# A change to a kernel

A Trainium2 kernel in Tile for eight cores. Each change is traced through the code before it is run; then its result is given, and at the end why.

## The inputs

From the reference program:

~~~python
kernel_name = 'mk_adaln_d1_jaxref_r8_2581e8'
~~~

The reference program's inputs, by name, type and shape, before any split over the cores:

~~~text
L0_attn_x: bfloat16 [16, 512, 128]
L0_attn_Wq: bfloat16 [128, 128]
L0_attn_bq: bfloat16 [128]
L0_attn_Wk: bfloat16 [128, 128]
L0_attn_bk: bfloat16 [128]
L0_attn_Wv: bfloat16 [128, 128]
L0_attn_bv: bfloat16 [128]
L0_attn_Wo: bfloat16 [128, 128]
L0_attn_bo: bfloat16 [128]
L0_attn_ln_g: bfloat16 [128]
L0_attn_ln_b: bfloat16 [128]
L0_ffn_router_w: bfloat16 [128, 8]
L0_ffn_w_in: bfloat16 [8, 128, 128]
L0_ffn_b_in: bfloat16 [8, 128]
L0_ffn_w_out: bfloat16 [8, 128, 128]
L0_ffn_b_out: bfloat16 [8, 128]
L0_c: bfloat16 [16, 128]
L0_wmod: bfloat16 [128, 768]
~~~

## The kernel

This version passes the check below. Lines that stand in the diff are not repeated here, as marked.

~~~python
import concourse.bass as bass
import concourse.tile as tile
from concourse import mybir
from concourse.libnrt import (
    PhysicalAddress,
    get_dma_mask_from_physical,
    logical_to_physical_core_id,
)
F32 = mybir.dt.float32
BF16 = mybir.dt.bfloat16
ACT = mybir.ActivationFunctionType
ALU = mybir.AluOpType
AX = mybir.AxisListType
ENG = mybir.EngineType
N_CORES = 8
S = 2
P = 128
J = 4
JH = 2
C = 128
H = 16
D = 8
E = 8
T = J * P
EPS = 1e-5
def input_shard_spec():
    mesh = ("core_a", "core_b", "hbm")
    return {"L0_attn_x": (mesh, None, None), "L0_c": (mesh, None)}
def kernel(tc, ins, outs):
    nc = tc.nc
    out = outs[0]
    pe, act, dve, pool_e, sp = nc.tensor, nc.scalar, nc.vector, nc.gpsimd, nc.sync
    with (
# ... lines 34 to 47 stand in the diff
        w_out = sb.tile([P, E, C], BF16, name="w_out")
# ... lines 49 to 113 stand in the diff
            for j in range(J):
                dve.bn_stats(out=st[:, j, :], in_=x_sb[:, s, j, :])
            for j in range(J):
# ... lines 117 to 142 stand in the diff
                          start=part == 0, stop=part == 1)
        modc = sb.tile([P, 5, S], F32, name="modc")
# ... lines 145 to 158 stand in the diff
            dve.tensor_scalar(out=gs[:], in0=ga_c, scalar1=0.0, scalar2=2.0, op0=ALU.is_ge, op1=ALU.mult)
# ... lines 160 to 190 stand in the diff
                              rhs=wmod[:, 5 * C :], start=part == 0, stop=part == 1)
            sgn = sb.tile([P, S, C], F32, name="sgn")
            dve.tensor_scalar(out=sgn[:], in0=gb_ps[:], scalar1=0.0, scalar2=0.5, op0=ALU.is_ge, op1=ALU.subtract)
            grow = sb.tile([P, S, C], F32, name="grow")
            act.activation(out=grow[:], in_=gb_ps[:], func=ACT.Abs, scale=2.0)
            dve.scalar_tensor_tensor(out=grow[:], in0=grow[:], scalar=0.5, in1=sgn[:], op0=ALU.max, op1=ALU.mult)
            wo_s = sb.tile([P, S, E, C], BF16, name="wo_s")
            for s in range(S):
# ... lines 199 to 358 stand in the diff
        dst = out.rearrange("(r s) (p h j) c -> s h p r j c", s=S, h=2, j=JH)
        pieces = [(s, h) for s in range(S) for h in range(2)]
        with tc.collective(replica_groups=[list(range(N_CORES))], shared_outs=[land[:]], sems=len(pieces)) as cc:
            for arm in tc.SwitchCoreId([ENG.Pool, ENG.SP], n=128):
                me = arm.logical % N_CORES
                if me == 0:
                    cc.wait_entry_barrier(synchronizes=[])
                    for i, (s, h) in enumerate(pieces):
                        total = 0
                        for r in range(1, N_CORES):
                            src_phys = logical_to_physical_core_id(arm.logical + r)
                            total += bin(get_dma_mask_from_physical(src_phys, arm.pa.phys)).count("1")
                        sp.dma_start(out=dst[s, h][:, 0], in_=y_sb[s][h][:])
                        zone = land[:, 1:, s, h * JH : (h + 1) * JH, :]
                        cc.wait_inc(cc.sems[i], total, acquire=[zone])
                        sp.dma_start(out=dst[s, h][:, 1:], in_=zone)
                else:
                    root = PhysicalAddress.from_phys(logical_to_physical_core_id(arm.logical - me))
                    mask_e = get_dma_mask_from_physical(arm.pa.phys, root.phys)
                    for i, (s, h) in enumerate(pieces):
                        cc.remote_dma(land[:, me, s, h * JH : (h + 1) * JH, :], y_sb[s][h][:],
                                      remote_sem=cc.sems[i], pid=root.pnc, routing_id=root.rid,
                                      dma_engine_mask=mask_e)
~~~

## The check

Each version is built for the chip and then run in the instruction-level simulator with its race detector on. The run must end, and the outputs must be finite and agree with the reference within bounds. A version can fail by a data race, a semaphore race, a deadlock, NaN or inf, wrong values, a read of memory that it has not written, or a refusal by the build. The simulator fills memory that was never written with NaN and refuses most reads of bytes that still belong to an earlier tile. Tile gives a tile its slot at its first write; tiles of one tag take their slots in the order in which the code first writes them, while other ready work may be reordered; a deadlock over slots is found when the kernel is built.

## Change 1, to the kernel above

~~~diff
--- before.py
+++ after.py
@@ -34,14 +34,15 @@
         tc.tile_pool(name="sb", bufs=1) as sb,
         tc.tile_pool(name="work", bufs=2) as wk,
         tc.tile_pool(name="hbuf", bufs=4) as hb,
-        tc.psum_pool(name="ps", bufs=8) as ps,
+        tc.psum_pool(name="ps", bufs=1) as ps,
     ):
-        def bank(name, shape=(P, 512), dt=F32):
-            return ps.tile(list(shape), dt, name=name, tag="bank")
+        def bank(s, i, name, shape=(P, 512), dt=F32):
+            return ps.tile(list(shape), dt, name=name, tag=f"bank{s}{i}")
         act.preload_act_table_set("natural_log_exp_and_others")
         x_sb = sb.tile([P, S, J, C], BF16, name="x_sb")
         wnat = sb.tile([P, 4, C], BF16, name="wnat")
-        rows = sb.tile([16, C], BF16, name="rows")
+        colb = sb.tile([P, 16], BF16, name="colb")
+        cT = sb.tile([P, S], BF16, name="cT")
         wmod = sb.tile([P, 6 * C], BF16, name="wmod")
         rw = sb.tile([P, E], BF16, name="rw")
         w_in = sb.tile([P, E, C], BF16, name="w_in")
@@ -49,65 +50,66 @@
         b_out = sb.tile([E, C], BF16, name="b_out")
         land = sb.tile([P, N_CORES, S, J, C], BF16, name="land")
         x_in = ins["L0_attn_x"]
-        def row(n):
-            return ins[n].rearrange("(o c) -> o c", o=1)
+        def col(n):
+            return ins[n].rearrange("(c o) -> c o", o=1)
+        act.dma_start(out=cT[:], in_=ins["L0_c"].rearrange("s c -> c s"))
         sp.dma_start(out=x_sb[:, 0], in_=x_in[0].rearrange("(p j) c -> p j c", j=J))
-        act.dma_start(out=rows[8:10, :], in_=ins["L0_c"][:, :])
-        sp.dma_start(out=rows[0:8, :], in_=ins["L0_ffn_b_in"][:, :])
-        act.dma_start(out=rows[10:11, :], in_=row("L0_attn_ln_g"))
-        sp.dma_start(out=rows[11:12, :], in_=row("L0_attn_ln_b"))
-        act.dma_start(out=rows[12:13, :], in_=row("L0_attn_bq"))
-        sp.dma_start(out=rows[13:14, :], in_=row("L0_attn_bv"))
-        act.dma_start(out=rows[14:15, :], in_=row("L0_attn_bo"))
+        act.dma_start(out=wmod[:], in_=ins["L0_wmod"][:, :])
         sp.dma_start(out=wnat[:, 0, :], in_=ins["L0_attn_Wk"][:, :])
-        act.dma_start(out=wmod[:], in_=ins["L0_wmod"][:, :])
+        sp.dma_start(out=wnat[:, 1, :], in_=ins["L0_attn_Wq"][:, :])
         sp.dma_start(out=x_sb[:, 1], in_=x_in[1].rearrange("(p j) c -> p j c", j=J))
-        act.dma_start(out=wnat[:, 1, :], in_=ins["L0_attn_Wq"][:, :])
         sp.dma_start(out=wnat[:, 2, :], in_=ins["L0_attn_Wv"][:, :])
-        act.dma_start(out=wnat[:, 3, :], in_=ins["L0_attn_Wo"][:, :])
+        sp.dma_start(out=colb[:, 12:13], in_=col("L0_attn_bq"))
+        sp.dma_start(out=colb[:, 13:14], in_=col("L0_attn_bv"))
+        sp.dma_start(out=wnat[:, 3, :], in_=ins["L0_attn_Wo"][:, :])
+        sp.dma_start(out=colb[:, 10:11], in_=col("L0_attn_ln_g"))
+        sp.dma_start(out=colb[:, 11:12], in_=col("L0_attn_ln_b"))
+        sp.dma_start(out=colb[:, 14:15], in_=col("L0_attn_bo"))
+        sp.dma_start(out=w_out[:], in_=ins["L0_ffn_w_out"].rearrange("e h d -> h e d"))
         sp.dma_start(out=w_in[:], in_=ins["L0_ffn_w_in"].rearrange("e d h -> d e h"))
         sp.dma_start(out=rw[:], in_=ins["L0_ffn_router_w"][:, :])
-        act.dma_start(out=w_out[:], in_=ins["L0_ffn_w_out"].rearrange("e h d -> h e d"))
+        sp.dma_start(out=colb[:, 0:8], in_=ins["L0_ffn_b_in"].rearrange("e h -> h e"))
         sp.dma_start(out=b_out[:], in_=ins["L0_ffn_b_out"][:, :])
         ci = sb.tile([P, 2, P], BF16, name="ci")
         cmat, ident = ci[:, 0, :], ci[:, 1, :]
-        pool_e.memset(ident, 1.0)
+        eps = sb.tile([P, 1], F32, name="eps")
+        inv_c = sb.tile([P, P], BF16, name="inv_c")
+        headones = sb.tile([P, H], BF16, name="headones")
+        spread = sb.tile([P, J, H, D], BF16, name="spread")
+        dve.memset(ident, 1.0)
+        dve.memset(eps[:], EPS)
+        dve.memset(headones[:], 1.0)
+        dve.memset(spread[:], 1.0)
+        dve.memset(inv_c[:], 1.0 / C)
+        nqm, gates, vs = [], [], []
+        for s in range(S):
+            nqm.append(sb.tile([P, P], BF16, name=f"nqm{s}"))
+            dve.memset(nqm[s][:, J * H :], 0.0)
+            vs.append(sb.tile([P, J, C + 1], BF16, name=f"v{s}"))
+            dve.memset(vs[s][:, :, C : C + 1], 1.0)
+        inv_blk = sb.tile([P, J, P], BF16, name="inv_blk")
+        dve.memset(inv_blk[:], 0.0)
+        for j in range(J):
+            dve.memset(inv_blk[:, j, 32 * j : 32 * j + 32], 1.0 / C)
+        hsel = sb.tile([P, J, 2, J, H], BF16, name="hsel")
+        dve.memset(hsel[:], 0.0)
+        zeros = sb.tile([P, P], BF16, name="zeros")
+        dve.memset(zeros[:], 0.0)
+        for s in range(S):
+            gates.append(sb.tile([P, J, P], BF16, name=f"gates{s}"))
+            dve.memset(gates[s][:], 0.0)
+        bo_s = sb.tile([P, S, C], BF16, name="bo_s")
+        dve.memset(bo_s[:], 0.0)
         pool_e.affine_select(out=ident, in_=ident, pattern=[[-1, P]], compare_op=ALU.is_equal,
                              fill=0.0, base=0, channel_multiplier=1)
-        eps = sb.tile([P, 1], F32, name="eps")
-        pool_e.memset(eps[:], EPS)
-        headones = sb.tile([P, H], BF16, name="headones")
-        pool_e.memset(headones[:], 1.0)
         pool_e.affine_select(out=headones[:], in_=headones[:], pattern=[[-D, H]], compare_op=ALU.is_ge,
                              fill=0.0, base=0, channel_multiplier=1)
         pool_e.affine_select(out=headones[:], in_=headones[:], pattern=[[D, H]], compare_op=ALU.is_ge,
                              fill=0.0, base=D - 1, channel_multiplier=-1)
-        mask = sb.tile([P, H, D], BF16, name="mask")
-        pool_e.tensor_copy(out=mask[:], in_=headones[:].unsqueeze(2).to_broadcast([P, H, D]))
-        maskf = mask[:].rearrange("p h d -> p (h d)")
-        spread = sb.tile([P, J, H, D], BF16, name="spread")
-        pool_e.memset(spread[:], 1.0)
-        pool_e.affine_select(out=spread[:], in_=spread[:], pattern=[[-H, J], [-1, H], [0, D]],
-                             compare_op=ALU.is_equal, fill=0.0, base=0, channel_multiplier=1)
-        nqm, gates, vs = [], [], []
-        for s in range(S):
-            nqm.append(sb.tile([P, P], BF16, name=f"nqm{s}"))
-            pool_e.memset(nqm[s][:, J * H :], 0.0)
-            vs.append(sb.tile([P, J, C + 1], BF16, name=f"v{s}"))
-            pool_e.memset(vs[s][:, :, C : C + 1], 1.0)
-        inv_c = sb.tile([P, P], BF16, name="inv_c")
-        pool_e.memset(inv_c[:], 1.0 / C)
-        pool_e.tensor_tensor(out=cmat, in0=ident, in1=inv_c[:], op=ALU.subtract)
-        zeros = sb.tile([P, P], BF16, name="zeros")
-        pool_e.memset(zeros[:], 0.0)
-        for s in range(S):
-            gates.append(sb.tile([P, J, P], BF16, name=f"gates{s}"))
-            pool_e.memset(gates[s][:], 0.0)
-        bo_s = sb.tile([P, S, C], BF16, name="bo_s")
-        pool_e.memset(bo_s[:], 0.0)
         ident4 = ident.unsqueeze(1).to_broadcast([P, J, P])
         xn = [sb.tile([P, J, C], BF16, name=f"xn{s}") for s in range(S)]
-        def norm1(s):
+        ln1 = [None] * S
+        def stats1(s):
             st = wk.tile([P, J, 6], F32, name="st")
             mv = wk.tile([P, J, 2], F32, name="mv")
             rstd = wk.tile([P, J], F32, name="rstd")
@@ -117,26 +119,23 @@
                 dve.bn_aggr(out=mv[:, j, :], in_=st[:, j, :])
             act.activation(out=rstd[:], in_=mv[:, :, 1], func=ACT.Ln, bias=eps[:])
             act.activation(out=rstd[:], in_=rstd[:], func=ACT.Exp, scale=-0.5)
-            for j in range(J):
-                dve.tensor_scalar(out=xn[s][:, j, :], in0=x_sb[:, s, j, :], scalar1=mv[:, j, 0:1],
-                                  scalar2=rstd[:, j : j + 1], op0=ALU.subtract, op1=ALU.mult)
-        norm1(0)
-        col_ps = bank("col_ps", (P, 16), BF16)
-        pe.transpose(col_ps[:, 0:15], rows[0:15, :], ident[0:15, 0:15])
-        cols = sb.tile([P, 16], F32, name="cols")
-        dve.tensor_copy(out=cols[:, 0:15], in_=col_ps[:, 0:15])
-        b_in_c, c_c, g_c, lb_c, bq_c = cols[:, 0:8], cols[:, 8:10], cols[:, 10:11], cols[:, 11:12], cols[:, 12:13]
+            ln1[s] = (mv, rstd)
+        def norm1(s, j, eng):
+            mv, rstd = ln1[s]
+            eng.tensor_scalar(out=xn[s][:, j, :], in0=x_sb[:, s, j, :], scalar1=mv[:, j, 0:1],
+                              scalar2=rstd[:, j : j + 1], op0=ALU.subtract, op1=ALU.mult)
+        stats1(0)
         cm = sb.tile([P, S], F32, name="cm")
-        dve.tensor_scalar(out=cm[:], in0=c_c, scalar1=-80.0, scalar2=None, op0=ALU.max)
+        dve.tensor_scalar(out=cm[:], in0=cT[:], scalar1=-80.0, scalar2=None, op0=ALU.max)
         act.activation(out=cm[:], in_=cm[:], func=ACT.Exp, scale=-1.0)
         dve.tensor_scalar(out=cm[:], in0=cm[:], scalar1=1.0, scalar2=None, op0=ALU.add)
         dve.reciprocal(out=cm[:], in_=cm[:])
         sil = sb.tile([P, S], F32, name="sil")
-        dve.tensor_tensor(out=sil[:], in0=cm[:], in1=c_c, op=ALU.mult)
+        dve.tensor_tensor(out=sil[:], in0=cm[:], in1=cT[:], op=ALU.mult)
         sc = sb.tile([P, 2, S], BF16, name="sc")
         dve.tensor_copy(out=sc[:, 0, :], in_=sil[:])
         dve.tensor_tensor(out=sc[:, 1, :], in0=sil[:], in1=sc[:, 0, :], op=ALU.subtract)
-        mod_ps = bank("mod_ps", (P, 5, S))
+        mod_ps = bank(1, 3, "mod_ps", (P, 5, S))
         for blk in range(5):
             for part in range(2):
                 pe.matmul(mod_ps[:, blk, :], lhsT=wmod[:, blk * C : (blk + 1) * C], rhs=sc[:, part, :],
@@ -145,14 +144,34 @@
         dve.tensor_copy(out=modc[:], in_=mod_ps[:])
         dve.tensor_scalar(out=modc[:, 1::3, :], in0=modc[:, 1::3, :], scalar1=1.0, scalar2=None, op0=ALU.add)
         sa_c, ca_c, ga_c, sb_c, cb_c = (modc[:, i, :] for i in range(5))
-        wT_ps = bank("wT_ps", (P, 4, C), BF16)
+        for j in range(J):
+            norm1(0, j, pool_e if j == 3 else dve)
+        wT_ps = bank(1, 2, "wT_ps", (P, 4, C), BF16)
         for i in range(3):
             pe.transpose(wT_ps[:, i, :], wnat[:, i, :], ident)
         wT = sb.tile([P, 4, C], BF16, name="wT")
         act.copy(out=wT[:, 0:3, :], in_=wT_ps[:, 0:3, :])
         WK, WQ, WV, WO = (wT[:, i, :] for i in range(4))
-        norm1(1)
-        def late_prep():
+        cols = sb.tile([P, 16], F32, name="cols")
+        dve.tensor_copy(out=cols[:, 10:15], in_=colb[:, 10:15])
+        g_c, lb_c, bq_c = cols[:, 10:11], cols[:, 11:12], cols[:, 12:13]
+        stats1(1)
+        for j in range(J):
+            norm1(1, j, pool_e if j >= 2 else dve)
+        pool_e.affine_select(out=spread[:], in_=spread[:], pattern=[[-H, J], [-1, H], [0, D]],
+                             compare_op=ALU.is_equal, fill=0.0, base=0, channel_multiplier=1)
+        mask = sb.tile([P, H, D], BF16, name="mask")
+        pool_e.tensor_copy(out=mask[:], in_=headones[:].unsqueeze(2).to_broadcast([P, H, D]))
+        maskf = mask[:].rearrange("p h d -> p (h d)")
+        for j in range(J):
+            pool_e.tensor_copy(out=hsel[:, j, :, j, :], in_=headones[:].unsqueeze(1).to_broadcast([P, 2, H]))
+        pool_e.tensor_tensor(out=cmat, in0=ident, in1=inv_c[:], op=ALU.subtract)
+        bv_ps = bank(1, 1, "bv_ps", (P, C))
+        pe.matmul(bv_ps[:], lhsT=colb[:, 13:14].to_broadcast([P, P]), rhs=ident, start=True, stop=True)
+        bvm = sb.tile([P, C], F32, name="bvm")
+        dve.tensor_tensor(out=bvm[:], in0=maskf, in1=bv_ps[:], op=ALU.mult)
+        prep = {}
+        def prep_wo():
             gt = sb.tile([P, S], F32, name="gt")
             dve.scalar_tensor_tensor(out=gt[:], in0=ga_c, scalar=-1.0, in1=ga_c, op0=ALU.mult, op1=ALU.max)
             gs = sb.tile([P, S], F32, name="gs")
@@ -160,31 +179,42 @@
             dve.tensor_scalar(out=gt[:], in0=gt[:], scalar1=0.25, scalar2=None, op0=ALU.max)
             gac = sb.tile([P, S], F32, name="gac")
             dve.scalar_tensor_tensor(out=gac[:], in0=gs[:], scalar=-1.0, in1=gt[:], op0=ALU.add, op1=ALU.mult)
-            pe.transpose(wT_ps[:, 3, :], wnat[:, 3, :], ident)
-            act.copy(out=WO, in_=wT_ps[:, 3, :])
+            prep["gac"] = gac
             wog = sb.tile([P, S, C], BF16, name="wog")
             wo2 = sb.tile([P, S, 2, C], BF16, name="wo2")
-            wo2_ps = bank("wo2_ps", (P, S, 2, C))
+            rhsM = sb.tile([P, S, 3, C], BF16, name="rhsM")
+            wo2_ps = bank(1, 0, "wo2_ps", (P, S, 2, C))
             for s in range(S):
                 pool_e.tensor_scalar(out=wog[:, s, :], in0=wnat[:, 3, :], scalar1=gac[:, s : s + 1], scalar2=None,
                                      op0=ALU.mult)
+                pool_e.tensor_copy(out=rhsM[:, s, 0, :], in_=cmat)
                 pe.matmul(wo2_ps[:, s].rearrange("p a c -> p (a c)"), lhsT=wog[:, s, :],
                           rhs=ci[:].rearrange("p a c -> p (a c)"), start=True, stop=True)
             act.activation(out=wo2[:], in_=wo2_ps[:], func=ACT.Copy, scale=g_c)
-            lb_bf = sb.tile([P, 1], BF16, name="lb_bf")
-            dve.tensor_copy(out=lb_bf[:], in_=lb_c)
-            bp_ps = bank("bp_ps", (P, 1))
-            pe.matmul(bp_ps[:], lhsT=WO, rhs=lb_bf[:], start=True, stop=True)
+            wo3_ps = bank(1, 1, "wo3_ps", (P, S, 2, C))
+            pe.matmul(wo3_ps[:].rearrange("p s a c -> p (s a c)"), lhsT=cmat,
+                      rhs=wo2[:].rearrange("p s a c -> p (s a c)"), start=True, stop=True)
+            act.copy(out=rhsM[:, :, 1:3, :], in_=wo3_ps[:])
+            prep["rhsM"] = rhsM
+        def prep_x():
+            gac = prep["gac"]
+            woT_ps = bank(1, 2, "woT_ps", (P, C), BF16)
+            pe.transpose(woT_ps[:], wnat[:, 3, :], ident)
+            act.copy(out=WO, in_=woT_ps[:])
+            bp_ps = bank(1, 3, "bp_ps", (P, 1))
+            pe.matmul(bp_ps[:], lhsT=WO, rhs=colb[:, 11:12], start=True, stop=True)
             bp = sb.tile([P, S], F32, name="bp")
             dve.scalar_tensor_tensor(out=bp[:], in0=cols[:, 14:15].to_broadcast([P, S]), scalar=bp_ps[:], in1=gac[:],
                                      op0=ALU.add, op1=ALU.mult)
-            xbT = sb.tile([P, S, J, P], BF16, name="xbT")
-            for s in range(S):
-                xt_ps = bank("xt_ps", (P, J, P), BF16)
-                for j in range(J):
-                    pe.transpose(xt_ps[:, j, :], x_sb[:, s, j, :], ident)
-                dve.tensor_scalar(out=xbT[:, s], in0=xt_ps[:], scalar1=bp[:, s : s + 1], scalar2=None, op0=ALU.add)
-            gb_ps = bank("gb_ps", (P, S, C))
+            prep["bp"] = bp
+            prep["xbT"] = sb.tile([P, S, J, P], BF16, name="xbT")
+        def prep_xbT(s):
+            xt_ps = bank(s, 3, "xt_ps", (P, J, P), BF16)
+            for j in range(J):
+                pe.transpose(xt_ps[:, j, :], x_sb[:, s, j, :], ident)
+            act.activation(out=prep["xbT"][:, s], in_=xt_ps[:], func=ACT.Identity, bias=prep["bp"][:, s : s + 1])
+        def prep_ffn():
+            gb_ps = bank(1, 1, "gb_ps", (P, S, C))
             for s in range(S):
                 for part in range(2):
                     pe.matmul(gb_ps[:, s, :], lhsT=sc[:, part, s : s + 1].to_broadcast([P, P]),
@@ -199,160 +229,212 @@
                 pool_e.tensor_tensor(out=wo_s[:, s], in0=w_out[:],
                                      in1=grow[:, s : s + 1, :].to_broadcast([P, E, C]), op=ALU.mult)
                 pool_e.tensor_tensor(out=bo_s[0:E, s, :], in0=b_out[:], in1=grow[0:E, s, :], op=ALU.mult)
+            prep["wo_s"] = wo_s
             sbb = sb.tile([P, S], BF16, name="sbb")
             dve.tensor_copy(out=sbb[:], in_=sb_c)
-            bi_ps = bank("bi_ps", (P, E, S))
+            bi_ps = bank(1, 2, "bi_ps", (P, E, S))
             for e in range(E):
                 pe.matmul(bi_ps[:, e, :], lhsT=w_in[:, e, :], rhs=sbb[:], start=True, stop=True)
             b_in_s = sb.tile([P, E, S], F32, name="b_in_s")
-            dve.tensor_tensor(out=b_in_s[:], in0=bi_ps[:], in1=b_in_c.unsqueeze(2).to_broadcast([P, E, S]), op=ALU.add)
-            return wo2, xbT, wo_s, sbb, b_in_s
-        bv_ps = bank("bv_ps", (P, C))
-        pe.matmul(bv_ps[:], lhsT=ident[0:15, 13:14].to_broadcast([15, P]), rhs=rows[0:15, :], start=True, stop=True)
-        bvm = sb.tile([P, C], F32, name="bvm")
-        dve.tensor_tensor(out=bvm[:], in0=maskf, in1=bv_ps[:], op=ALU.mult)
-        onT = [sb.tile([P, J, P], BF16, name=f"onT{s}") for s in range(S)]
+            dve.tensor_tensor(out=b_in_s[:], in0=bi_ps[:], in1=colb[:, 0:8].unsqueeze(2).to_broadcast([P, E, S]), op=ALU.add)
+            prep["sbb"], prep["b_in_s"] = sbb, b_in_s
+        eqr = [sb.tile([P, J, P], BF16, name=f"eqr{s}") for s in range(S)]
+        mst = [sb.tile([P, 3, C], BF16, name=f"mst{s}") for s in range(S)]
         h2T = [sb.tile([P, J, P], BF16, name=f"h2T{s}") for s in range(S)]
+        gT = [sb.tile([P, J, P], BF16, name=f"gT{s}") for s in range(S)]
+        g_sb = [sb.tile([P, E, T], BF16, name=f"g_sb{s}") for s in range(S)]
         y_sb = [[sb.tile([P, JH, C], BF16, name=f"y{s}_{h}") for h in range(2)] for s in range(S)]
-        hT = [None] * S
-        eqT = [None] * S
-        ek = [None] * S
-        def qkv(s):
-            t_ps = bank("t_ps", (P, J, P), BF16)
+        n_ps_gates = [3, 0]
+        lasts = [None] * S
+        def flat(ap):
+            return ap.rearrange("p j t -> p (j t)")
+        def rstd_rows(s, cen_ps, i_var, i_r):
+            sq = wk.tile([P, J, P], BF16, name="sq")
+            act.activation(out=flat(sq[:]), in_=cen_ps[:], func=ACT.Square)
+            var_ps = bank(s, i_var, "var_ps", (P, P))
+            for j in range(J):
+                pe.matmul(var_ps[:], lhsT=inv_blk[:, j, :], rhs=sq[:, j, :], start=j == 0, stop=j == J - 1)
+            yield
+            lv = wk.tile([P, P], F32, name="lv")
+            act.activation(out=lv[:], in_=var_ps[:], func=ACT.Ln, bias=eps[:])
+            r = wk.tile([P, P], BF16, name="r")
+            act.activation(out=r[:], in_=lv[:], func=ACT.Exp, scale=-0.5)
+            r_ps = bank(s, i_r, "r_ps", (P, J, P))
+            for j in range(J):
+                pe.matmul(r_ps[:, j, :], lhsT=ident[:, 32 * j : 32 * j + 1].to_broadcast([P, P]), rhs=r[:],
+                          start=True, stop=True)
+            yield r_ps
+        def chain(s):
+            t_ps = bank(s, 0, "t_ps", (P, J, P), BF16)
             for j in range(J):
                 pe.transpose(t_ps[:, j, :], xn[s][:, j, :], ident)
-            hT[s] = wk.tile([P, J, P], BF16, name="hT")
-            act.activation(out=hT[s][:], in_=t_ps[:], func=ACT.Identity, bias=sa_c[:, s : s + 1], scale=ca_c[:, s : s + 1])
-            kT_ps = bank("kT_ps")
-            pe.matmul(kT_ps[:], lhsT=WK, rhs=hT[s][:], start=True, stop=True)
+            hT = wk.tile([P, J, P], BF16, name="hT")
+            act.activation(out=hT[:], in_=t_ps[:], func=ACT.Identity, bias=sa_c[:, s : s + 1], scale=ca_c[:, s : s + 1])
+            yield
+            q_ps = bank(s, 2, "q_ps")
+            pe.matmul(q_ps[:], lhsT=colb[:, 12:13].to_broadcast([P, P]), rhs=ident4, start=True, stop=False)
+            kT_ps = bank(s, 1, "kT_ps")
+            pe.matmul(kT_ps[:], lhsT=WK, rhs=hT[:], start=True, stop=True)
+            for j in range(J):
+                pe.matmul(q_ps[:, j * C : (j + 1) * C], lhsT=hT[:, j, :], rhs=WQ, start=False, stop=j == J - 1)
             nkm = wk.tile([P, 1], BF16, name="nkm")
             dve.tensor_reduce(out=nkm[:], in_=kT_ps[:], axis=AX.X, op=ALU.max, negate=True)
-            q_ps = bank("q_ps")
-            pe.matmul(q_ps[:], lhsT=ident[0:15, 12:13].to_broadcast([15, P]),
-                      rhs=rows[0:15, :].unsqueeze(1).to_broadcast([15, J, C]), start=True, stop=False)
-            for j in range(J):
-                pe.matmul(q_ps[:, j * C : (j + 1) * C], lhsT=hT[s][:, j, :], rhs=WQ, start=False, stop=j == J - 1)
             dve.tensor_reduce(out=nqm[s][:, 0 : J * H], in_=q_ps[:].rearrange("p (g d) -> p g d", d=D), axis=AX.X,
                               op=ALU.max, negate=True)
-            v_ps = bank("v_ps")
-            for j in range(J):
-                pe.matmul(v_ps[:, j * C : (j + 1) * C], lhsT=hT[s][:, j, :], rhs=WV, start=True, stop=True)
+            v_ps = bank(s, 3, "v_ps")
+            for j in range(J):
+                pe.matmul(v_ps[:, j * C : (j + 1) * C], lhsT=hT[:, j, :], rhs=WV, start=True, stop=True)
             act.copy(out=vs[s][:, :, 0:C], in_=v_ps[:].rearrange("p (j c) -> p j c", j=J))
-            k_ps = bank("k_ps")
-            pe.matmul(k_ps[:], lhsT=nkm[:].to_broadcast([P, P]), rhs=ident4, start=True, stop=False)
-            for j in range(J):
-                pe.matmul(k_ps[:, j * C : (j + 1) * C], lhsT=hT[s][:, j, :], rhs=WK, start=False, stop=j == J - 1)
-            ek[s] = wk.tile([P, J, C], BF16, name="ek")
-            act.activation(out=ek[s][:], in_=k_ps[:], func=ACT.Exp)
-            qT_ps = bank("qT_ps")
-            pe.matmul(qT_ps[:], lhsT=WQ, rhs=hT[s][:], start=True, stop=False)
-            nqT_ps = bank("nqT_ps", (P, P), BF16)
+            yield
+            k_ps = bank(s, 0, "k_ps")
+            pe.matmul(k_ps[:], lhsT=zeros[:], rhs=ident4, start=True, stop=False)
+            for j in range(J):
+                pe.matmul(k_ps[:, j * C : (j + 1) * C], lhsT=hT[:, j, :], rhs=WK, start=False, stop=False)
+            pe.matmul(k_ps[:], lhsT=nkm[:].to_broadcast([P, P]), rhs=ident4, start=False, stop=True)
+            ek = wk.tile([P, J, C], BF16, name="ek")
+            act.activation(out=ek[:], in_=k_ps[:], func=ACT.Exp)
+            qT_ps = bank(s, 1, "qT_ps")
+            pe.matmul(qT_ps[:], lhsT=WQ, rhs=hT[:], start=True, stop=False)
+            nqT_ps = bank(s, 2, "nqT_ps", (P, P), BF16)
             pe.transpose(nqT_ps[:], nqm[s][:], ident)
             nqT = wk.tile([P, P], BF16, name="nqT")
             dve.tensor_copy(out=nqT[:], in_=nqT_ps[:])
             for j in range(J):
                 pe.matmul(qT_ps[:, j * P : (j + 1) * P], lhsT=spread[:, j].rearrange("k h d -> k (h d)"), rhs=nqT[:],
                           start=False, stop=j == J - 1)
-            eqT[s] = wk.tile([P, J, P], BF16, name="eqT")
-            act.activation(out=eqT[s][:], in_=qT_ps[:], func=ACT.Exp, bias=bq_c)
-        def rstd_rows(cen_ps, name):
-            sq = wk.tile([P, T], BF16, name="sq")
-            act.activation(out=sq[:], in_=cen_ps[:], func=ACT.Square)
-            var_ps = bank("var_ps")
-            pe.matmul(var_ps[:], lhsT=inv_c[:], rhs=sq[:], start=True, stop=True)
-            r = wk.tile([P, T], F32, name="r")
-            act.activation(out=r[:], in_=var_ps[:], func=ACT.Ln, bias=eps[:])
-            act.activation(out=r[:], in_=r[:], func=ACT.Exp, scale=-0.5)
-            return r
-        def attend(s):
-            st_ps = bank("st_ps", (P, C + 1))
-            for j in range(J):
-                pe.matmul(st_ps[:], lhsT=ek[s][:, j, :], rhs=vs[s][:, j, :], start=j == 0, stop=j == J - 1)
+            yield
+            eqT = wk.tile([P, J, P], BF16, name="eqT")
+            act.activation(out=eqT[:], in_=qT_ps[:], func=ACT.Exp, bias=bq_c)
+            st_ps = bank(s, 3, "st_ps", (P, C + 1))
+            for j in range(J):
+                pe.matmul(st_ps[:], lhsT=ek[:, j, :], rhs=vs[s][:, j, :], start=j == 0, stop=j == J - 1)
             rk = wk.tile([P, 1], F32, name="rk")
             dve.reciprocal(out=rk[:], in_=st_ps[:, C : C + 1])
             stt = wk.tile([P, C], F32, name="stt")
             dve.scalar_tensor_tensor(out=stt[:], in0=st_ps[:, 0:C], scalar=rk[:], in1=maskf, op0=ALU.mult, op1=ALU.mult)
             state = wk.tile([P, C], BF16, name="state")
             dve.tensor_tensor(out=state[:], in0=stt[:], in1=bvm[:], op=ALU.add)
-            den_ps = bank("den_ps")
-            pe.matmul(den_ps[:], lhsT=maskf, rhs=eqT[s][:], start=True, stop=True)
-            rden = wk.tile([P, T], F32, name="rden")
-            act.activation(out=rden[:], in_=den_ps[:], func=ACT.Ln)
-            act.activation(out=rden[:], in_=rden[:], func=ACT.Exp, scale=-1.0)
-            o_ps = bank("o_ps")
-            pe.matmul(o_ps[:], lhsT=state[:], rhs=eqT[s][:], start=True, stop=True)
-            oT = wk.tile([P, T], BF16, name="oT")
-            dve.tensor_tensor(out=oT[:], in0=o_ps[:], in1=rden[:], op=ALU.mult)
-            oc_ps = bank("oc_ps")
-            pe.matmul(oc_ps[:], lhsT=cmat, rhs=oT[:], start=True, stop=True)
-            r = rstd_rows(oc_ps, "o")
-            dve.tensor_tensor(out=onT[s][:].rearrange("p j t -> p (j t)"), in0=oc_ps[:], in1=r[:], op=ALU.mult)
-        def route(s):
-            xc_ps = bank("xc_ps")
-            pe.matmul(xc_ps[:], lhsT=cmat, rhs=xbT[:, s], start=True, stop=False)
-            pe.matmul(xc_ps[:], lhsT=wo2[:, s, 0, :], rhs=onT[s][:], start=False, stop=True)
-            r = rstd_rows(xc_ps, "x")
-            dve.scalar_tensor_tensor(out=h2T[s][:].rearrange("p j t -> p (j t)"), in0=xc_ps[:], scalar=cb_c[:, s : s + 1],
-                                     in1=r[:], op0=ALU.mult, op1=ALU.mult)
-            l_ps = bank("l_ps", (P, J, E))
-            pe.matmul(l_ps[:], lhsT=sbb[:, s : s + 1].to_broadcast([P, P]),
+            yield
+            den_ps = bank(s, 2, "den_ps", (P, P))
+            for j in range(J):
+                pe.matmul(den_ps[:], lhsT=hsel[:, j].rearrange("p a j h -> p (a j h)"), rhs=eqT[:, j, :],
+                          start=j == 0, stop=j == J - 1)
+            ld = wk.tile([P, P], F32, name="ld")
+            act.activation(out=ld[:], in_=den_ps[:], func=ACT.Ln)
+            rd = wk.tile([P, P], BF16, name="rd")
+            act.activation(out=rd[:], in_=ld[:], func=ACT.Exp, scale=-1.0)
+            sT_ps = bank(s, 3, "sT_ps", (P, C), BF16)
+            pe.transpose(sT_ps[:], state[:], ident)
+            sT = wk.tile([P, C], BF16, name="sT")
+            dve.tensor_copy(out=sT[:], in_=sT_ps[:])
+            yield
+            rd_ps = bank(s, 0, "rd_ps", (P, J, P))
+            for j in range(J):
+                pe.matmul(rd_ps[:, j, :], lhsT=spread[:, j].rearrange("k h d -> k (h d)"), rhs=rd[:], start=True, stop=True)
+            m_ps = bank(s, 1, "m_ps", (P, 3 * C))
+            pe.matmul(m_ps[:], lhsT=sT[:], rhs=prep["rhsM"][:, s].rearrange("p a c -> p (a c)"), start=True, stop=True)
+            act.copy(out=mst[s][:].rearrange("p a c -> p (a c)"), in_=m_ps[:])
+            eqn = wk.tile([P, J, P], BF16, name="eqn")
+            dve.tensor_tensor(out=eqn[:], in0=eqT[:], in1=rd_ps[:], op=ALU.mult)
+            yield
+            oc_ps = bank(s, 2, "oc_ps")
+            pe.matmul(oc_ps[:], lhsT=mst[s][:, 0, :], rhs=eqn[:], start=True, stop=True)
+            for r_ps in rstd_rows(s, oc_ps, 3, 0):
+                yield
+            dve.tensor_tensor(out=eqr[s][:], in0=eqn[:], in1=r_ps[:], op=ALU.mult)
+            xc_ps = bank(s, 1, "xc_ps")
+            pe.matmul(xc_ps[:], lhsT=cmat, rhs=prep["xbT"][:, s], start=True, stop=False)
+            pe.matmul(xc_ps[:], lhsT=mst[s][:, 1, :], rhs=eqr[s][:], start=False, stop=True)
+            yield
+            first = True
+            for r_ps in rstd_rows(s, xc_ps, 3, 0):
+                if first:
+                    xc = wk.tile([P, J, P], BF16, name="xc")
+                    act.activation(out=flat(xc[:]), in_=xc_ps[:], func=ACT.Copy, scale=cb_c[:, s : s + 1])
+                    first = False
+                yield
+            dve.tensor_tensor(out=h2T[s][:], in0=xc[:], in1=r_ps[:], op=ALU.mult)
+            l_ps = bank(s, 2, "l_ps", (P, J, E))
+            pe.matmul(l_ps[:], lhsT=prep["sbb"][:, s : s + 1].to_broadcast([P, P]),
                       rhs=rw[:].unsqueeze(1).to_broadcast([P, J, E]), start=True, stop=False)
             for j in range(J):
                 pe.matmul(l_ps[:, j, :], lhsT=h2T[s][:, j, :], rhs=rw[:], start=False, stop=j == J - 1)
+            yield
             top = wk.tile([P, J, 8], F32, name="top")
             for j in range(J):
                 dve.max(out=top[:, j, :], in_=l_ps[:, j, :])
             d = wk.tile([P, J, E], F32, name="d")
             dve.tensor_tensor(out=d[:], in0=l_ps[:], in1=top[:, :, 0:1].to_broadcast([P, J, E]), op=ALU.subtract)
+            ex = wk.tile([P, J, E], F32, name="ex")
+            lasts[s] = act.activation(out=ex[:], in_=d[:], func=ACT.Exp)
             sel = wk.tile([P, J, E], F32, name="sel")
             dve.tensor_tensor(out=sel[:], in0=l_ps[:], in1=top[:, :, 1:2].to_broadcast([P, J, E]), op=ALU.is_ge)
-            ex = wk.tile([P, J, E], F32, name="ex")
-            last = act.activation(out=ex[:], in_=d[:], func=ACT.Exp)
+            yield
             sm = wk.tile([P, J], F32, name="sm")
             dve.tensor_reduce(out=sm[:], in_=ex[:], axis=AX.X, op=ALU.add)
+            dve.tensor_tensor(out=sel[:], in0=sel[:], in1=ex[:], op=ALU.mult)
             rs = wk.tile([P, J], F32, name="rs")
             dve.reciprocal(out=rs[:], in_=sm[:])
-            dve.tensor_tensor(out=sel[:], in0=sel[:], in1=ex[:], op=ALU.mult)
             dve.tensor_tensor(out=gates[s][:, :, 0:E], in0=sel[:], in1=rs[:].unsqueeze(2).to_broadcast([P, J, E]),
                               op=ALU.mult)
-            return last
-        first_gelu = []
+            gT_ps = bank(s, 2, "gT_ps", (P, J, P), BF16)
+            for j in range(J):
+                pe.transpose(gT_ps[:, j, :], gates[s][:, j, :], ident)
+            dve.tensor_copy(out=gT[s][:], in_=gT_ps[:])
+            for e in range(n_ps_gates[s], E):
+                sp.dma_start(out=g_sb[s][:, e, :], in_=flat(gT[s][e : e + 1]).unsqueeze(1).to_broadcast([1, P, T]))
+            yield
+        gelus = []
         def moe(s):
-            gT_ps = bank("gT_ps", (P, J, P), BF16)
-            for j in range(J):
-                pe.transpose(gT_ps[:, j, :], gates[s][:, j, :], ident)
-            gT = wk.tile([P, J, P], BF16, name="gT")
-            dve.tensor_copy(out=gT[:], in_=gT_ps[:])
-            y_ps = bank("y_ps", (P, J, C))
+            xbT, wo_s, b_in_s = prep["xbT"], prep["wo_s"], prep["b_in_s"]
+            y_ps = bank(s, 3, "y_ps", (P, J, C))
             pe.matmul(y_ps[:], lhsT=zeros[:], rhs=ident4, start=True, stop=False)
             for j in range(J):
                 pe.matmul(y_ps[:, j, :], lhsT=xbT[:, s, j, :], rhs=ident, start=False, stop=False)
-                pe.matmul(y_ps[:, j, :], lhsT=onT[s][:, j, :], rhs=wo2[:, s, 1, :], start=False, stop=False)
-                pe.matmul(y_ps[:, j, :], lhsT=gT[:, j, :], rhs=bo_s[:, s, :], start=False, stop=False)
+                pe.matmul(y_ps[:, j, :], lhsT=eqr[s][:, j, :], rhs=mst[s][:, 2, :], start=False, stop=False)
+                pe.matmul(y_ps[:, j, :], lhsT=gT[s][:, j, :], rhs=bo_s[:, s, :], start=False, stop=False)
+            hs = {}
+            def hidden(e):
+                if e < E:
+                    h_ps = bank(s, e % 2, "h_ps")
+                    pe.matmul(h_ps[:], lhsT=w_in[:, e, :], rhs=h2T[s][:], start=True, stop=True)
+                    hs[e] = h_ps
+            hidden(0)
+            hidden(1)
             for e in range(E):
-                h_ps = bank("h_ps")
-                pe.matmul(h_ps[:], lhsT=w_in[:, e, :], rhs=h2T[s][:], start=True, stop=True)
-                g_ps = bank("g_ps")
-                pe.matmul(g_ps[:], lhsT=ident[:, e : e + 1].to_broadcast([P, P]), rhs=gT[:], start=True, stop=True)
-                h = hb.tile([P, T], BF16, name="h")
-                ge = act.activation(out=h[:], in_=h_ps[:], func=ACT.Gelu_apprx_tanh, bias=b_in_s[:, e, s : s + 1])
-                first_gelu.append(ge)
+                h = hb.tile([P, J, P], BF16, name="h")
+                ge = act.activation(out=flat(h[:]), in_=hs[e][:], func=ACT.Gelu_apprx_tanh, bias=b_in_s[:, e, s : s + 1])
+                gelus.append(ge)
                 hg = hb.tile([P, J, P], BF16, name="hg")
-                dve.tensor_tensor(out=hg[:].rearrange("p j t -> p (j t)"), in0=h[:], in1=g_ps[:], op=ALU.mult)
+                if e < n_ps_gates[s]:
+                    g_ps = bank(s, 2, "g_ps")
+                    pe.matmul(g_ps[:], lhsT=ident[:, e : e + 1].to_broadcast([P, P]), rhs=gT[s][:], start=True, stop=True)
+                    dve.tensor_tensor(out=flat(hg[:]), in0=flat(h[:]), in1=g_ps[:], op=ALU.mult)
+                else:
+                    dve.tensor_tensor(out=flat(hg[:]), in0=flat(h[:]), in1=g_sb[s][:, e, :], op=ALU.mult)
+                hidden(e + 2)
                 for j in range(J):
                     pe.matmul(y_ps[:, j, :], lhsT=hg[:, j, :], rhs=wo_s[:, s, e, :], start=False,
                               stop=e == E - 1 and j == J - 1)
+                yield
             act.copy(out=y_sb[s][0][:], in_=y_ps[:, 0:JH, :])
             dve.tensor_copy(out=y_sb[s][1][:], in_=y_ps[:, JH:, :])
+            yield
+        extra = {1: prep_wo, 3: prep_x, 4: lambda: prep_xbT(0), 5: prep_ffn, 6: lambda: prep_xbT(1)}
+        chains = [chain(0), chain(1)]
+        live = [True, True]
+        k = 0
+        while any(live):
+            for s in range(S):
+                if live[s] and k >= s:
+                    live[s] = next(chains[s], "end") != "end"
+                if s == 0 and k in extra:
+                    extra[k]()
+            k += 1
         for s in range(S):
-            qkv(s)
-        wo2, xbT, wo_s, sbb, b_in_s = late_prep()
-        for s in range(S):
-            attend(s)
-        lasts = [route(s) for s in range(S)]
-        for s in range(S):
-            moe(s)
-        for ge in first_gelu:
+            for _ in moe(s):
+                pass
+        for ge in gelus:
             tc.add_manual_dep(ge.ins, lasts[-1].ins.name,
                               mybir.DependencyInfo(mybir.DependencyClass.NoSync, mybir.DependencyReason.DATA),
                               reason="one table switch")
~~~

### Trace

1. Hunks in order.
- Pools: `ps` goes from 8 buffers of one tag to `bufs=1` with tags `bank{s}{i}`. `rows` is replaced by `colb` [P,16] and `cT` [P,2].
- Loads: vectors arrive as columns, mostly on SP.
- Constants: memsets move from GpSimd to DVE. `inv_blk` and `hsel` are new.
- Norm 1: split into `stats1` and a per-j `norm1`, some of it on GpSimd.
- Weights: `wo2` is followed by `wo3_ps` and `rhsM`. The prep is cut into four functions.
- Attention: `chain(s)` is a generator. The denominators and variances are packed into [P,P] banks.
- MoE: gates reach all partitions through SBUF by DMA (`g_sb`), or through `g_ps` for e<3 of s=0. `hidden` prefetches.
- The driver staggers the two chains by one step.

2. PSUM space. The tags used are bank00 to bank03 and bank10 to bank13, which makes 8. The largest shapes are [P,512] F32, [P,S,2,C] F32 = 512 words and [P,J,P] F32 = 512 words, each exactly 2 KiB. `m_ps` has 384 words. Eight banks of eight are used, so the space fits.

3. With one buffer per tag, does any tile get its first write before the last access to its predecessor has been written in the code? That could be a cycle. For s=0:
- bank00: `t_ps` (read by `hT`), `k_ps` (read by `ek`), `rd_ps` (read by `eqn`), `r_ps` (read by `eqr`), second `r_ps` (read by `h2T`), then the even `h_ps`.
- bank01: `kT_ps` (read by `nkm`), `qT_ps` (read by `eqT` one step later), `m_ps`, `xc_ps` (read by `sq` and `xc`), the odd `h_ps`.
- bank02: `q_ps`, `nqT_ps`, `den_ps`, `oc_ps` (read only by `sq`), `l_ps`, `gT_ps`, `g_ps`.
- bank03: `v_ps`, `st_ps`, `sT_ps`, `xt_ps`, `var_ps` twice, `y_ps`.

In each list the last reader is written before the next first write. `xc` reads `xc_ps` in the step after `sq`, and bank01 is next written only in `moe`.

4. The prep functions mix into s=1's tags. Chain 1 runs its step n at k=n+1, after `extra[k]`.
- Before the loop: `mod_ps` on 13, `wT_ps` on 12, `bv_ps` on 11, each already read.
- k=1: `wo2_ps` on 10 and `wo3_ps` on 11, both copied out, then chain 1's `t_ps` on 10.
- k=2: `q_ps` 12, `kT_ps` 11, `v_ps` 13, all read in the step.
- k=3: `woT_ps` 12 and `bp_ps` 13, both read, then `k_ps` 10, `qT_ps` 11, `nqT_ps` 12.
- k=4: `xt_ps` on 03, after chain 0's `sT` copy. Chain 1's step 3 reads `qT_ps` 11 and writes `st_ps` 13.
- k=5: `gb_ps` 11 and `bi_ps` 12, then `den_ps` 12 and `sT_ps` 13.
- k=6: `xt_ps` 13, then `rd_ps` 10 and `m_ps` 11.

No tile outlives its successor's first write. The code order itself satisfies every slot edge, so no cycle exists.

5. Does `hidden(e + 2)` overwrite an unread bank? At e=0, `hs[0]` on bank 0 is read by the gelu, then `hidden(2)` takes bank 0. At e=5, `hidden(7)` takes bank 1 after gelu 5. At e=6 and 7, `if e < E` stops it.

6. Work tiles with two buffers. `hT`, `eqT`, `ek`, `eqn`, `xc` occur twice, one per chain. `sq`, `lv`, `r` occur four times: `sq` for s0 at k=6, s1 at k=7, s0 again at k=9, s1 again at k=10, and `lv`, `r` one step later each. By k=9 the k=6 `sq` was consumed by its `var_ps` matmuls. `mv` and `rstd` are two each, kept in `ln1`.

7. Generator mechanics. `rstd_rows` yields None, then `r_ps`, so after the `for` loop `r_ps` is the bank tile. In the second use, `first` makes `xc` once. `chain` itself yields None, so `!= "end"` holds until it is exhausted. `prep["rhsM"]` (k=1) comes before chain 0 step 5, `xbT` (k=4) before step 8, and `sbb` (k=5) before step 11.

8. New reads against writers. `colb` columns 0:8 and 10 to 14 are loaded. `cols` copies only 10:15, and its columns 10, 11, 12 and 14 are used. Columns 8, 9 and 15 are never read. `wT[:, 3]` is written by `act.copy(out=WO...)` before `bp_ps`. `rhsM[..0..]` comes from `cmat`, which GpSimd writes before the loop, and 1:3 from `wo3_ps`. `hsel`, `inv_blk` and `zeros` are fully set. `nqm` columns 64 on are zeroed and 0:64 reduced.

9. Are the packed denominators right? `hsel[:, j, :, j, :]` is `headones`, so row (a,j,h) of `den_ps` sums `eqT[:, j]` over head h. All 2·4·16 = 128 rows are positive, so Ln is finite. `spread` is 1 at k = 16j+h, so `rd_ps[(h d), j, t] = rd[16j+h, t]`. Rows 64 on meet zeros times finite values.

10. Is the state algebra kept? The old code normalised per output channel after `state`. `stt` and `bvm` are both masked to the same head, so dividing `eqT` per head gives the same product. `m_ps` = `sT`ᵀ·`rhsM` = state·[cmat, cmat·wo2₀, cmat·wo2₁]. Then `oc_ps` = (state·cmat)ᵀ·`eqn`, the centred output, and `eqr` carries the per-token rstd. `xc_ps` and `y_ps` equal the old `onT` products.

11. Variance. `inv_blk[:, j, 32j:32j+32]` puts block j's mean square on rows 32j to 32j+31, and all 128 rows are filled. The `ident[:, 32j:32j+1]` broadcast picks row 32j for `r_ps[:, j]`. `r`, `rd` and `xc` are now bf16. An error in `r` scales a token's whole normalised row, of the size of the rounding `h2T` already had; the bounds are not printed.

12. Bias matmuls. `colb[:, 12:13]` broadcast against `ident4` gives bq[n] in every j block, and `bv_ps` gives bv[n]. `k_ps` starts with zeros over all 512 columns and adds `nkm` last with `start=False`. The PSUM page says `first_mm` clears the whole bank's bits, and `q_ps`, `k_ps` and `bv_ps` each have exactly one, over their full width.

13. Operands. DVE inputs hold at most one PSUM tensor each (`rd_ps`, `r_ps`, `g_ps`, `bi_ps`). GpSimd reads and writes only SBUF. PSUM writes narrower than 4 bytes are transposes only. Every compute operand starts at partition 0.

14. Gate DMA. `flat(gT[s][e : e + 1]).unsqueeze(1).to_broadcast([1, P, T])` reads one partition with a zero step. The destination `g_sb[s][:, e, :]` is [P,T], the same 65536 elements, each named once; the DMA page allows a repeated source. Ranks differ, 3 against 2, and the Trainium skill does not say whether the builder objects. For s=0, e = 3 to 7 are loaded and `g_ps` serves 0 to 2. For s=1 all eight are loaded. The multiply reads exactly these, and Tile orders it after the DMA.

15. Column loads such as `"s c -> c s"` have a strided last dimension. The DMA page calls this one descriptor per element. `colb[:, 0:8]` has 1024 short runs, far below 65,535 per engine.

16. The gelu edge still names `lasts[-1]`, which is chain 1's `ex`, set at step 12 before any `moe` call. It points backwards. The collective tail is untouched, and each `y_sb` tile is written once.

17. Weighing. No slot cycle, unwritten read or algebra error was found. The riskiest new access is the multiply's read of `g_sb[s][:, e, :]`, closed by `for e in range(n_ps_gates[s], E)`, which loads exactly the e that the `else` branch uses. What remains is a builder refusal of the rank mismatch or strided loads, and bf16 rounding near the bounds. The forecast is a pass.

Verdict before the run: it passes the check (chance of passing: 79 in 100).

### Result

The version passed the check.

## Why change 1 passed

A near version read memory that it had not written, or went out of bounds:

~~~text
concourse.bass_interp.WorkerFailure: Worker process crashed during simulation: 1 (exit code 1), 2 (exit code 1), 3 (exit code 1), 4 (exit code 1), 5 (exit code 1), 6 (exit code 1), 7 (exit code 1), 8 (exit code 1)
Worker 1 raised RuntimeError: Attempt to read data for sbuf tensor colb_109 (id: 8) accessed memory that's partially uninitialized
(The other workers' errors are in this exception's `raised`, and on stderr.)
~~~

From that version to this one:

~~~diff
--- before.py
+++ after.py
@@ -154,5 +154,5 @@
         WK, WQ, WV, WO = (wT[:, i, :] for i in range(4))
         cols = sb.tile([P, 16], F32, name="cols")
-        dve.tensor_copy(out=cols[:, 8:15], in_=colb[:, 8:15])
+        dve.tensor_copy(out=cols[:, 10:15], in_=colb[:, 10:15])
         g_c, lb_c, bq_c = cols[:, 10:11], cols[:, 11:12], cols[:, 12:13]
         stats1(1)
@@ -288,6 +288,7 @@
             yield
             k_ps = bank(s, 0, "k_ps")
-            for j in range(J):
-                pe.matmul(k_ps[:, j * C : (j + 1) * C], lhsT=hT[:, j, :], rhs=WK, start=True, stop=False)
+            pe.matmul(k_ps[:], lhsT=zeros[:], rhs=ident4, start=True, stop=False)
+            for j in range(J):
+                pe.matmul(k_ps[:, j * C : (j + 1) * C], lhsT=hT[:, j, :], rhs=WK, start=False, stop=False)
             pe.matmul(k_ps[:], lhsT=nkm[:].to_broadcast([P, P]), rhs=ident4, start=False, stop=True)
             ek = wk.tile([P, J, C], BF16, name="ek")
~~~

`colb` is now filled by separate column loads: `colb[:, 0:8]` and one column each at 10, 11, 12, 13 and 14. Nothing writes columns 8 and 9, because `c` has its own tile `cT`, or column 15, which holds no item. A copy from `colb` therefore must keep to the loaded columns. `dve.tensor_copy(out=cols[:, 10:15], in_=colb[:, 10:15])` does: all five source columns have a load, and only `cols` columns 10, 12 and 14 are read later (`lb_c` names column 11, but nothing reads it).

The near version copied `colb[:, 8:15]`. Seven columns were read, of which 8 and 9 had no writer. Its message, "sbuf tensor colb_109 (id: 8) accessed memory that's partially uninitialized", names that tensor, and "partially" fits two unwritten columns among five written ones. The message does not name the instruction, but every line that reads `colb` is printed, and the other reads stay inside 0:8 or 11 to 13, so the copy is the reader. The rule comes from the check and the message: a copy may not include bytes that nothing wrote, even if the copied values are never used.

The second hunk of that diff mends a different fault, which the message does not report. The near version set `start=True` on each of the four column blocks of `k_ps`. By the PSUM page each such matmul clears the bits of the whole bank, so the closing `nkm` matmul would have overwritten the first three blocks instead of adding to them.

Another close place is the one-buffer PSUM tags. Each bank's last reader is written in the code before the next tile's first write.

On a chip. No chip run of this version is shown, and a pass in the simulator leaves that open.

The trace in hindsight. The forecast was right. Step 8 decided it: it lists the writers of `colb`, finds columns 8, 9 and 15 unread, and notes "`cols` copies only 10:15", which is the line the near version lacked.

Step 3 is false in "`xc` reads `xc_ps` in the step after `sq`". `rstd_rows` writes `sq` and `var_ps` and yields; the loop body under `if first:` then writes `xc` before `chain` itself yields, so both fall in the same chain step (step 9). The slot finding stands. Step 8 is false in that column 11 of `cols` is used: `lb_c` names it, but nothing reads `lb_c`, and `bp_ps` takes `colb[:, 11:12]` directly.

The pass settles the doubts of steps 14, 15 and 17 on the rank mismatch and the strided loads, and those of steps 11 and 17 on bf16 rounding. No step rested on left-out lines.

To carry over. When a packed tile is reloaded piece by piece and one item moves to a tile of its own, list the columns that each load writes, and check that every wide copy from the tile stays inside them.
